# Layer-1 attention value product: wider moving window over a flat, zero-filled value buffer, with a new rotation of the general PSUM banks

A Trainium2 kernel in raw Bass, reviewed for correctness before it was run.

## The reference

~~~python
import numpy as np
import jax
import jax.numpy as jnp
def _softmax(x, axis=-1):
    return jax.nn.softmax(x, axis=axis)
def _gelu(x):
    return jax.nn.gelu(x, approximate=True)
def _silu(x):
    return jax.nn.silu(x)
def _sigmoid(x):
    return jax.nn.sigmoid(x)
def _layernorm(x, axis=-1, eps=1e-05):
    m = jnp.mean(x, axis=axis, keepdims=True)
    v = jnp.var(x, axis=axis, keepdims=True)
    return (x - m) / jnp.sqrt(v + eps)
def _scatter_add(tgt, idx, src, axis=0):
    return tgt.at[idx].add(src)
def _segment_sum(src, seg, n):
    return jax.ops.segment_sum(src, seg, n)
kernel_name = 'mk_flamingo_gated_d2_seqx_r8_8b016d'
def setup_inputs(seed: int=0):
    np.random.seed(seed)
    _w = jnp.asarray
    def _rec_inputs():
        import jax
        import jax.numpy as jnp
        _rk = jax.random.key(seed)
        x = -0.0002928 + 1 * jax.random.normal(jax.random.fold_in(_rk, 1), (32, 128, 128), jnp.float32)
        _lenS = 128 - jax.random.randint(jax.random.fold_in(_rk, 7), (32,), 0, max(1, 128 // 4) + 1, jnp.int32)
        _lenS2 = 77 - jax.random.randint(jax.random.fold_in(_rk, 8), (32,), 0, max(1, 77 // 4) + 1, jnp.int32)
        _ctx_1024P = jax.random.normal(jax.random.fold_in(_rk, 11), (32, 16, 128), jnp.float32)
        _ctx_1024c = jax.random.dirichlet(jax.random.fold_in(_rk, 511), 0.3 * jnp.ones((16,), jnp.float32), (32, 77))
        _ctx_1024t = jnp.einsum('bsk,bkd->bsd', _ctx_1024c, _ctx_1024P)
        _ctx_1024t = _ctx_1024t * jax.lax.rsqrt(jnp.mean(jnp.square(_ctx_1024t)) + 1e-12) * 0.953939
        ctx_1024 = -1.52775e-05 + 0.999936 * (_ctx_1024t + 0.3 * jax.random.normal(jax.random.fold_in(_rk, 611), (32, 77, 128), jnp.float32))
        _g = jax.random.normal(jax.random.fold_in(_rk, 9001), (2, 2), jnp.float32)
        _g = jnp.sign(_g) * jnp.maximum(jnp.abs(_g), 1.0) + (_g == 0) * 1.0
        g_xattn = _g[0]
        g_ffn = _g[1]
        return (x, ctx_1024, g_xattn, g_ffn)
    x, ctx_1024, g_xattn, g_ffn = _rec_inputs()
    def _L0_xattn_setup():
        import jax, jax.numpy as jnp
        import numpy as np
        DIM = 128
        NUM_HEADS = 8
        HEAD_DIM = 64
        INNER = NUM_HEADS * HEAD_DIM
        key = jax.random.key(seed)
        ks = jax.random.split(key, 7)
        B, N, M = (8, 64, 512)
        x = jax.random.normal(ks[0], (B, N, DIM), dtype=jnp.float32)
        context = jax.random.normal(ks[1], (B, M, DIM), dtype=jnp.float32)
        s_in = 1.0 / np.sqrt(DIM)
        s_inner = 1.0 / np.sqrt(INNER)
        Wq = jax.random.normal(ks[2], (DIM, INNER), dtype=jnp.float32) * s_in
        Wk = jax.random.normal(ks[3], (DIM, INNER), dtype=jnp.float32) * s_in
        Wv = jax.random.normal(ks[4], (DIM, INNER), dtype=jnp.float32) * s_in
        Wo = jax.random.normal(ks[5], (INNER, DIM), dtype=jnp.float32) * s_inner
        bo = jax.random.normal(ks[6], (DIM,), dtype=jnp.float32) * 0.01
        return {'x': x, 'context': context, 'Wq': Wq, 'Wk': Wk, 'Wv': Wv, 'Wo': Wo, 'bo': bo}
    _L0_xattn_all = _L0_xattn_setup()
    _L0_xattn_in = {k: v for k, v in _L0_xattn_all.items() if k in ('Wq', 'Wk', 'Wv', 'Wo', 'bo')}
    del _L0_xattn_all
    def _L0_ffn_setup():
        import jax, jax.numpy as jnp
        import numpy as np
        D, H, N, K = (128, 256, 8, 2)
        B, S = (4, 256)
        key = jax.random.key(seed)
        ks = jax.random.split(key, 4)
        x = jax.random.normal(ks[0], (B, S, D), dtype=jnp.float32)
        Wr = jax.random.normal(ks[1], (N, D), dtype=jnp.float32) / np.sqrt(D)
        br = jnp.zeros((N,), jnp.float32)
        Wl1 = jax.random.normal(ks[2], (N, D, 2 * H), dtype=jnp.float32) / np.sqrt(D)
        bl1 = jnp.zeros((N, 2 * H), jnp.float32)
        Wl2 = jax.random.normal(ks[3], (N, H, D), dtype=jnp.float32) / np.sqrt(H)
        bl2 = jnp.zeros((N, D), jnp.float32)
        biases_N = jnp.zeros((N,), jnp.float32)
        return {'x': x, 'Wr': Wr, 'br': br, 'Wl1': Wl1, 'bl1': bl1, 'Wl2': Wl2, 'bl2': bl2, 'biases_N': biases_N}
    _L0_ffn_all = _L0_ffn_setup()
    _L0_ffn_in = {k: v for k, v in _L0_ffn_all.items() if k in ('Wr', 'br', 'Wl1', 'bl1', 'Wl2', 'bl2', 'biases_N')}
    del _L0_ffn_all
    def _L1_xattn_setup():
        import jax, jax.numpy as jnp
        import numpy as np
        D_MODEL = 128
        N_HEADS = 16
        D_K = D_MODEL // N_HEADS
        SCALE = float(np.sqrt(D_K))
        key = jax.random.key(seed)
        ks = jax.random.split(key, 11)
        B, L, D = (2, 256, D_MODEL)
        s = 1.0 / np.sqrt(D)
        inp = {'q': jax.random.normal(ks[0], (B, L, D), dtype=jnp.float32), 'k': jax.random.normal(ks[1], (B, L, D), dtype=jnp.float32), 'v': jax.random.normal(ks[2], (B, L, D), dtype=jnp.float32), 'Wq': jax.random.normal(ks[3], (D, D), dtype=jnp.float32) * s, 'bq': jnp.zeros((D,), dtype=jnp.float32), 'Wk': jax.random.normal(ks[4], (D, D), dtype=jnp.float32) * s, 'bk': jnp.zeros((D,), dtype=jnp.float32), 'Wv': jax.random.normal(ks[5], (D, D), dtype=jnp.float32) * s, 'bv': jnp.zeros((D,), dtype=jnp.float32), 'Wo': jax.random.normal(ks[6], (D, D), dtype=jnp.float32) * s, 'bo': jnp.zeros((D,), dtype=jnp.float32)}
        return inp
    _L1_xattn_all = _L1_xattn_setup()
    _L1_xattn_in = {k: v for k, v in _L1_xattn_all.items() if k in ('Wq', 'bq', 'Wk', 'bk', 'Wv', 'bv', 'Wo', 'bo')}
    del _L1_xattn_all
    def _L1_ffn_setup():
        import jax, jax.numpy as jnp
        import numpy as np
        HIDDEN = 128
        NUM_EXPERTS = 8
        TOP_K = 2
        key = jax.random.key(seed)
        k_x, k_r, k_w1, k_w2 = jax.random.split(key, 4)
        x = jax.random.normal(k_x, (4, 256, HIDDEN), dtype=jnp.float32)
        router_w = jax.random.normal(k_r, (NUM_EXPERTS, HIDDEN), dtype=jnp.float32) * HIDDEN ** (-0.5)
        w1 = jax.random.normal(k_w1, (NUM_EXPERTS, HIDDEN, 2 * HIDDEN), dtype=jnp.float32) * HIDDEN ** (-0.5)
        w2 = jax.random.normal(k_w2, (NUM_EXPERTS, 2 * HIDDEN, HIDDEN), dtype=jnp.float32) * (2 * HIDDEN) ** (-0.5)
        return {'x': x, 'router_w': router_w, 'w1': w1, 'w2': w2}
    _L1_ffn_all = _L1_ffn_setup()
    _L1_ffn_in = {k: v for k, v in _L1_ffn_all.items() if k in ('router_w', 'w1', 'w2')}
    del _L1_ffn_all
    return {'x': x, 'ctx_1024': ctx_1024, 'g_xattn': g_xattn, 'g_ffn': g_ffn, 'L0_xattn_Wq': _L0_xattn_in['Wq'], 'L0_xattn_Wk': _L0_xattn_in['Wk'], 'L0_xattn_Wv': _L0_xattn_in['Wv'], 'L0_xattn_Wo': _L0_xattn_in['Wo'], 'L0_xattn_bo': _L0_xattn_in['bo'], 'L0_ffn_Wr': _L0_ffn_in['Wr'], 'L0_ffn_br': _L0_ffn_in['br'], 'L0_ffn_Wl1': _L0_ffn_in['Wl1'], 'L0_ffn_bl1': _L0_ffn_in['bl1'], 'L0_ffn_Wl2': _L0_ffn_in['Wl2'], 'L0_ffn_bl2': _L0_ffn_in['bl2'], 'L0_ffn_biases_N': _L0_ffn_in['biases_N'], 'L1_xattn_Wq': _L1_xattn_in['Wq'], 'L1_xattn_bq': _L1_xattn_in['bq'], 'L1_xattn_Wk': _L1_xattn_in['Wk'], 'L1_xattn_bk': _L1_xattn_in['bk'], 'L1_xattn_Wv': _L1_xattn_in['Wv'], 'L1_xattn_bv': _L1_xattn_in['bv'], 'L1_xattn_Wo': _L1_xattn_in['Wo'], 'L1_xattn_bo': _L1_xattn_in['bo'], 'L1_ffn_router_w': _L1_ffn_in['router_w'], 'L1_ffn_w1': _L1_ffn_in['w1'], 'L1_ffn_w2': _L1_ffn_in['w2']}
def reference(x, ctx_1024, g_xattn, g_ffn, L0_xattn_Wq, L0_xattn_Wk, L0_xattn_Wv, L0_xattn_Wo, L0_xattn_bo, L0_ffn_Wr, L0_ffn_br, L0_ffn_Wl1, L0_ffn_bl1, L0_ffn_Wl2, L0_ffn_bl2, L0_ffn_biases_N, L1_xattn_Wq, L1_xattn_bq, L1_xattn_Wk, L1_xattn_bk, L1_xattn_Wv, L1_xattn_bv, L1_xattn_Wo, L1_xattn_bo, L1_ffn_router_w, L1_ffn_w1, L1_ffn_w2):
    import jax
    import jax.numpy as jnp
    def _L0_xattn_ref(x, context, Wq, Wk, Wv, Wo, bo):
        import jax, jax.numpy as jnp
        import numpy as np
        DIM = 128
        NUM_HEADS = 8
        HEAD_DIM = 64
        INNER = NUM_HEADS * HEAD_DIM
        B, N, _ = x.shape
        M = context.shape[1]
        scale = HEAD_DIM ** (-0.5)
        q = (x @ Wq).reshape(B, N, NUM_HEADS, HEAD_DIM).transpose(0, 2, 1, 3)
        k = (context @ Wk).reshape(B, M, NUM_HEADS, HEAD_DIM).transpose(0, 2, 1, 3)
        v = (context @ Wv).reshape(B, M, NUM_HEADS, HEAD_DIM).transpose(0, 2, 1, 3)
        attn = jax.nn.softmax(jnp.einsum('bhnd,bhmd->bhnm', q, k) * scale, axis=-1)
        out = jnp.einsum('bhnm,bhmd->bhnd', attn, v)
        out = out.transpose(0, 2, 1, 3).reshape(B, N, INNER)
        return out @ Wo + bo
    def _L0_ffn_ref(x, Wr, br, Wl1, bl1, Wl2, bl2, biases_N):
        import jax, jax.numpy as jnp
        import numpy as np
        D, H, N, K = (128, 256, 8, 2)
        B, S = (4, 256)
        Bb, Ss, Dd = x.shape
        scores_BSN = jnp.einsum('bsd,nd->bsn', x, Wr) + br
        w_BSN = jax.nn.softmax(scores_BSN, axis=-1)
        _, idx_BSK = jax.lax.top_k(scores_BSN + biases_N[None, None, :], K)
        val_BSK = jnp.take_along_axis(w_BSN, idx_BSK, axis=-1)
        val_BSK = val_BSK / jnp.sum(val_BSK, axis=-1, keepdims=True)
        M = Bb * Ss
        x_MD = x.reshape(M, Dd)
        idx_MK = idx_BSK.reshape(M, K)
        val_MK = val_BSK.reshape(M, K)
        h_NM2H = jnp.einsum('md,ndh->nmh', x_MD, Wl1) + bl1[:, None, :]
        a_NMH, b_NMH = (h_NM2H[..., :H], h_NM2H[..., H:])
        y_NMD = jnp.einsum('nmh,nhd->nmd', jax.nn.silu(a_NMH) * b_NMH, Wl2) + bl2[:, None, :]
        ew_MN = jnp.zeros((M, N), x.dtype)
        ew_MN = ew_MN.at[jnp.arange(M)[:, None], idx_MK].set(val_MK)
        y_MD = jnp.einsum('mn,nmd->md', ew_MN, y_NMD)
        return y_MD.reshape(Bb, Ss, Dd)
    def _L1_xattn_ref(q, k, v, Wq, bq, Wk, bk, Wv, bv, Wo, bo):
        import jax, jax.numpy as jnp
        import numpy as np
        D_MODEL = 128
        N_HEADS = 16
        D_K = D_MODEL // N_HEADS
        SCALE = float(np.sqrt(D_K))
        B, L, D = q.shape
        H, Dk = (N_HEADS, D_K)
        def proj(x, W, b):
            y = x @ W + b
            return y.reshape(B, -1, H, Dk).transpose(0, 2, 1, 3)
        qh = proj(q, Wq, bq)
        kh = proj(k, Wk, bk)
        vh = proj(v, Wv, bv)
        scores = jnp.einsum('bhqd,bhkd->bhqk', qh, kh) / SCALE
        attn = jax.nn.softmax(scores, axis=-1)
        out = jnp.einsum('bhqk,bhkd->bhqd', attn, vh)
        out = out.transpose(0, 2, 1, 3).reshape(B, -1, D)
        return out @ Wo + bo
    def _L1_ffn_ref(x, router_w, w1, w2):
        import jax, jax.numpy as jnp
        import numpy as np
        HIDDEN = 128
        NUM_EXPERTS = 8
        TOP_K = 2
        bsz, seq, hidden = x.shape
        tokens = x.reshape(-1, hidden)
        logits = tokens @ router_w.T
        topk_vals, topk_idx = jax.lax.top_k(logits, TOP_K)
        weights = jax.nn.softmax(topk_vals, axis=-1)
        h = jnp.einsum('td,edf->etf', tokens, w1)
        h = jax.nn.gelu(h, approximate=False)
        out_all = jnp.einsum('etf,efd->etd', h, w2)
        out_ted = jnp.transpose(out_all, (1, 0, 2))
        gathered = jnp.take_along_axis(out_ted, topk_idx[:, :, None], axis=1)
        output = jnp.sum(weights[:, :, None] * gathered, axis=1)
        return output.reshape(bsz, seq, hidden)
    x = x + jnp.tanh(g_xattn[0]) * _L0_xattn_ref(_layernorm(x, axis=-1), ctx_1024, L0_xattn_Wq, L0_xattn_Wk, L0_xattn_Wv, L0_xattn_Wo, L0_xattn_bo)
    x = x + jnp.tanh(g_ffn[0]) * _L0_ffn_ref(_layernorm(x, axis=-1), L0_ffn_Wr, L0_ffn_br, L0_ffn_Wl1, L0_ffn_bl1, L0_ffn_Wl2, L0_ffn_bl2, L0_ffn_biases_N)
    x = x + jnp.tanh(g_xattn[1]) * _L1_xattn_ref(_layernorm(x, axis=-1), ctx_1024, ctx_1024, L1_xattn_Wq, L1_xattn_bq, L1_xattn_Wk, L1_xattn_bk, L1_xattn_Wv, L1_xattn_bv, L1_xattn_Wo, L1_xattn_bo)
    x = x + jnp.tanh(g_ffn[1]) * _L1_ffn_ref(_layernorm(x, axis=-1), L1_ffn_router_w, L1_ffn_w1, L1_ffn_w2)
    return x
_drawn_inputs = setup_inputs
def setup_inputs(seed=0):
    import zlib
    import numpy as np
    out = dict(_drawn_inputs(seed))
    spreads = {'g_ffn': (-1.0, 0.6),
     'L0_ffn_br': (0.0, 0.1),
     'L0_ffn_bl1': (0.0, 0.1),
     'L0_ffn_bl2': (0.0, 0.1),
     'L0_ffn_biases_N': (0.0, 0.1),
     'L1_xattn_bq': (0.0, 0.1),
     'L1_xattn_bk': (0.0, 0.8),
     'L1_xattn_bv': (0.0, 0.1),
     'L1_xattn_bo': (0.0, 0.1)}
    factors = {}
    for name, (base, spread) in spreads.items():
        noise = np.random.default_rng([zlib.crc32(name.encode()), seed]).standard_normal(out[name].shape)
        drawn = base * np.exp(spread * noise) if base else spread * noise
        out[name] = jnp.asarray(drawn.astype(out[name].dtype))
    for name, factor in factors.items():
        out[name] = (out[name] * factor).astype(out[name].dtype)
    return out
~~~

## The kernel before

This version passed the check below.

Parts that the change does not touch are left out, as marked.

~~~python
from contextlib import ExitStack
import concourse.bass as bass
from concourse import mybir
ALU = mybir.AluOpType
ACT = mybir.ActivationFunctionType
AX = mybir.AxisListType
F32 = mybir.dt.float32
F32R = mybir.dt.float32r
U32 = mybir.dt.uint32
P = 128
EPS = 1e-5
PSUM_BANK = 512
PSUM_BANKS = 8
class Lane:
    def __init__(self, name, counts, semaphore):
        self.name, self.counts, self.semaphore = name, counts, semaphore
        self.steps, self.waited = [], {}
    def wait(self, *tickets):
        for ticket in tickets:
            if ticket is not None and self.waited.get(ticket[0], 0) < ticket[1]:
                self.waited[ticket[0]] = ticket[1]
                self.steps.append(("wait", *ticket, 0))
    def run(self, emit, *tickets, signal=None, by=1):
# ... lines 24 to 27 left out
        self.semaphore(signal)
        self.counts[signal] = self.counts.get(signal, 0) + by
        return signal, self.counts[signal]
    def play(self, eng):
        for kind, what, arg, by in self.steps:
            if kind == "wait":
                eng.wait_ge(self.semaphore(what), arg)
            else:
                ins = what(eng)
                if arg is not None:
                    ins.then_inc(self.semaphore(arg), by)
def flamingo_two_layers(nc, a, out):
    x_dram, ctx_dram = a["x"], a["ctx_1024"]
    NSEQ, SEQ, D = x_dram.shape
    _, NKEY, _ = ctx_dram.shape
    INNER0 = a["L0_xattn_Wq"].shape[1]
    NEXP, _, TWOH0 = a["L0_ffn_Wl1"].shape
    HID1 = a["L1_ffn_w1"].shape[2]
    DK0, DK1 = 64, 8
    NH0, NH1 = INNER0 // DK0, D // DK1
    HALVES1 = NH1 // 8
    GS = 4
    NG = NSEQ // GS
    GT = GS * SEQ
    GK = GS * NKEY
    CTX_ROWS = NSEQ * NKEY
    CTX_BLOCKS = (CTX_ROWS + P - 1) // P
    ROW1 = 32
    UH = 8
    UNIT_ROWS = UH * NKEY
    CHUNKS = (UNIT_ROWS + P - 1) // P
    chunk_rows = [min(P, UNIT_ROWS - c * P) for c in range(CHUNKS)]
    chunk_key = [c * P % NKEY for c in range(CHUNKS)]
    REP = max(k + n for k, n in zip(chunk_key, chunk_rows))
    REP_COPIES = (REP + NKEY - 1) // NKEY
    assert SEQ == P and D == P and GT == PSUM_BANK and NH0 == UH and NH1 == 2 * UH
    assert TWOH0 == 4 * P and HID1 == 2 * P and NEXP == 8
    with ExitStack() as stack:
        def sbuf(name, shape, dt=F32):
            return stack.enter_context(nc.sbuf_tensor(name, shape, dt))
        semaphores = {}
        def semaphore(name):
            if name not in semaphores:
                semaphores[name] = stack.enter_context(nc.semaphore(name))
            return semaphores[name]
        counts = {}
        sync = Lane("sync", counts, semaphore)
        pe = Lane("pe", counts, semaphore)
        act = Lane("act", counts, semaphore)
        dve = Lane("dve", counts, semaphore)
        pool = Lane("pool", counts, semaphore)
        def load(lane, dst, src, name, scattered=False):
            return lane.run(lambda e: e.dma_start(dst, src, allow_slow_non_contiguous=scattered),
                            signal="in_" + name, by=16)
        x_res = sbuf("x_res", [P, NSEQ, D])
        ident = sbuf("ident", [P, P])
        iota8 = sbuf("iota8", [P, NEXP])
        head_mask = sbuf("head_mask", [P, 4])
        gates_raw = sbuf("gates_raw", [P, 4])
        gates = sbuf("gates", [P, 4])
# ... lines 88 to 117 left out
        xt_l = sbuf("xt_l", [P, 2, GT], F32R)
        row_head = sbuf("row_head", [P, CHUNKS, UH])
        prob = sbuf("prob", [P, 2, UH, NKEY])
        prob_t = sbuf("prob_t", [P, 2, UH, SEQ])
        row_max = sbuf("row_max", [P, 2, UH])
        inv_sum = sbuf("inv_sum", [P, 2, NH1])
        row_sum = sbuf("row_sum", [P, 2, UH])
        o_sb = sbuf("o_sb", [P, 2, D])
        o_t = sbuf("o_t", [P, 2, SEQ])
        scores = sbuf("scores", [P, 2, GS, NEXP])
        ranked = sbuf("ranked", [P, 2, GS, NEXP])
        top_val = sbuf("top_val", [P, 2, GS, 8])
        top_idx = sbuf("top_idx", [P, 2, GS, 8], U32)
        top_idf = sbuf("top_idf", [P, 2, GS, 2])
        hot1 = sbuf("hot1", [P, 2, GS, NEXP])
        hot2 = sbuf("hot2", [P, 2, GS, NEXP])
        hot_d = sbuf("hot_d", [P, 2, GS, NEXP])
        hot_s = sbuf("hot_s", [P, 2, GS, NEXP])
        lead = sbuf("lead", [P, 2, GS])
        lead_w = sbuf("lead_w", [P, 2, GS])
        ew = sbuf("ew", [P, 2, GS, 32])
        ew_t = sbuf("ew_t", [P, 2, P])
        acted = sbuf("acted", [P, 2, 2, GT])
        hidden = sbuf("hidden", [P, 2, 2, GT])
        up_raw = sbuf("up_raw", [P, 2, TWOH0])
        with nc.sbuf_tensor("ctx_raw", [P, 2 * GS * NH0 * NKEY + CTX_BLOCKS * D], F32) as ctx_raw:
            ctx_stage = ctx_raw[:, 2 * GS * NH0 * NKEY:].rearrange("p (n d) -> p n d", d=D)
        layer0_only = ExitStack()
        k0_t = layer0_only.enter_context(nc.sbuf_tensor("k0_t", [P, 2, 2, GS, NH0, NKEY], F32R))
        vo0 = layer0_only.enter_context(nc.sbuf_tensor("vo0", [NKEY, 2, NH0, D], F32))
        layer0_only.close()
        q1_t = sbuf("q1_t", [P, 2, 2, GT], F32R)
        k1_t = sbuf("k1_t", [P, 2, 2, GK], F32R)
        k1_diag = sbuf("k1_diag", [P, 2, 2, GS, 4, NKEY], F32R)
        v1_rows = sbuf("v1_rows", [P, 2, HALVES1, CHUNKS, UH, DK1 + 1])
        ctx_rep = sbuf("ctx_rep", [P, 2, REP_COPIES, NKEY])
        v1_raw = sbuf("v1_raw", [P, CHUNKS, HALVES1, UH, DK1])
        prob_extra = sbuf("prob_extra", [P, UH, NKEY])
        banks = stack.enter_context(nc.psum_tensor("banks", [P, PSUM_BANKS, PSUM_BANK], F32))
        def past(tickets, n, *rest, first=None):
            return first if n < 0 else tickets[(n, *rest) if rest else n]
        def split_weight(lane, name, stage, hi, lo, *after):
            th = lane.run(lambda e: e.tensor_copy(hi, stage), *after, signal=name + "_hi")
            return lane.run(lambda e: e.tensor_tensor(lo, stage, hi.bitcast(F32), ALU.subtract), th,
                            signal=name + "_lo")
        raw = [view[:, i, j, :] for view in (acted, hidden) for i in (0, 1) for j in (0, 1)]
        t_ctx = []
        ctx_flat = ctx_dram.rearrange("b k d -> (b k) d")
        full_blocks = CTX_ROWS // P
        t_x = []
        xg = x_dram.rearrange("b p d -> p b d")
        t_x.append(load(sync, x_res[:, 0:GS, :], xg[:, 0:GS, :], "x0"))
        t_ctx_full = load(act, ctx_stage[:, 0:full_blocks, :],
                          ctx_flat[0:full_blocks * P, :].rearrange("(n p) d -> p n d", p=P), "ctx")
        tail = CTX_ROWS - full_blocks * P
        t_ctx_tail = load(act, ctx_stage[0:tail, full_blocks, :], ctx_flat[full_blocks * P:, :], "ctx_tail")
        raw_w = {}
        t_raw = {}
        for slot, (name, src) in enumerate((("wk0", a["L0_xattn_Wk"]), ("wq0", a["L0_xattn_Wq"]),
                                            ("wv0", a["L0_xattn_Wv"]))):
            raw_w[name] = raw[slot]
# ... lines 179 to 202 left out
        t_rh = pool.run(lambda e: e.affine_select(
            out=rh, in_=rh, compare_op=ALU.is_ge, fill=0.0, base=0, pattern=[[P, CHUNKS], [-NKEY, UH]],
            channel_multiplier=1), t_rh, signal="row_head")
        t_row_head = pool.run(lambda e: e.affine_select(
            out=rh, in_=rh, compare_op=ALU.is_ge, fill=0.0, base=NKEY - 1, pattern=[[-P, CHUNKS], [NKEY, UH]],
            channel_multiplier=-1), t_rh, signal="row_head")
        hm = head_mask[:, :]
        t_mask = pool.run(lambda e: e.memset(hm, 1.0), signal="head_mask")
        for i in range(4):
            q = head_mask[ROW1 * i:ROW1 * (i + 1), :]
            t_q = pool.run(lambda e, q=q: e.affine_select(
                out=q, in_=q, compare_op=ALU.is_ge, fill=0.0, base=0, pattern=[[-DK1, 4]], channel_multiplier=1),
                t_mask, signal="head_mask_part")
            t_mask_last = pool.run(lambda e, q=q: e.affine_select(
                out=q, in_=q, compare_op=ALU.is_ge, fill=0.0, base=DK1 - 1, pattern=[[DK1, 4]],
                channel_multiplier=-1), t_q, signal="head_mask_part")
        t_mask = t_mask_last
# ... lines 220 to 229 left out
        GEN = [6, 7]
        bank_free = {n: None for n in range(PSUM_BANKS)}
        gen_turn = [0]
        def gen_bank():
            n = GEN[gen_turn[0] % len(GEN)]
            gen_turn[0] += 1
            return n, bank_free[n]
        t_ctx_t = []
        for first in range(0, CTX_BLOCKS, 4):
            n, free = gen_bank()
            last = min(first + 4, CTX_BLOCKS)
            for j in range(first, last):
                rows = min(P, CTX_ROWS - j * P)
                t = pe.run(lambda e, j=j, rows=rows, n=n, first=first: e.transpose(
                    banks[:, n, (j - first) * P:(j - first) * P + rows], ctx_stage[0:rows, j, :],
                    ident[0:rows, 0:rows]), free, t_ident, t_ctx_full, t_ctx_tail,
                    signal="ctx_transposed" if j == last - 1 else None)
            c0, c1 = first * P, min(last * P, CTX_ROWS)
            th = act.run(lambda e, n=n, c0=c0, c1=c1: e.activation(ctx_th[:, c0:c1], banks[:, n, 0:c1 - c0],
                                                                   ACT.Copy), t, signal="ctx_th")
# ... lines 250 to 259 left out
        for slot, name in ((5, "wk0"), (6, "wq0"), (7, "wv0")):
            n, free = gen_bank()
            w_t[name] = raw[slot]
            for blk in range(INNER0 // P):
                t = pe.run(lambda e, n=n, name=name, blk=blk: e.transpose(
                    banks[:, n, blk * P:(blk + 1) * P], raw_w[name][:, blk * P:(blk + 1) * P], ident[:, :]),
                    t_raw[name], t_ident, free, signal="weight_transposed")
# ... lines 267 to 274 left out
        def head_products(name, left, right, hi, lo, *after):
            for k in (0, 1):
                n, free = gen_bank()
                rows = slice(DK0 * k, DK0 * (k + 1))
                for blk in range(NH0 // 2):
                    t = pe.run(lambda e, n=n, blk=blk, rows=rows: e.matmul(
                        banks[:, n, blk * D:(blk + 1) * D], left(rows, blk), right(rows, blk),
                        start=True, stop=True, tile_position=(rows.start, 0)), free, *after,
                        signal=name + "_product")
                src = banks[:, n, :].rearrange("p (h d) -> p h d", d=D)
# ... lines 285 to 287 left out
                t_w[name] = bank_free[n] = dve.run(lambda e, src=src, mine=mine: e.tensor_tensor(
                    mine(lo), src, mine(hi).bitcast(F32), ALU.subtract), t, signal=name + "_lo")
        block_of = lambda v: (lambda rows, blk: v[rows, blk * P:(blk + 1) * P])
        head_products("wqk", block_of(w_t["wk0"]), block_of(w_t["wq0"]), wqk_h, wqk_l, t_w["wq0"], t_w["wk0"])
        head_products("wvo", block_of(w_t["wv0"]), lambda rows, blk: raw_w["wo0"][rows, blk, :], wvo_h, wvo_l,
                      t_w["wv0"], t_raw["wo0"])
        def split_layer1_attention_weights():
# ... lines 295 to 318 left out
        def load_expert(layer, e8):
            width = TWOH0 if layer == 0 else HID1
            slot = e8 % 2
            stage = up_raw[:, slot, 0:width]
            src = (a["L0_ffn_Wl1"] if layer == 0 else a["L1_ffn_w1"])[e8]
            t_in = sync.run(lambda e: e.dma_start(stage, src), up_raw_free.get(slot), signal=f"in_up_slot{slot}",
                            by=16)
            t_up[layer, e8] = up_raw_free[slot] = split_weight(
                pool, "up_split", stage, up_h[:, e8, 0:width], up_l[:, e8, 0:width], t_in, up_read.get(e8))
        x_ready = {b: t_x[b // GS] for b in range(NSEQ)}
        x_read = {b: None for b in range(NSEQ)}
# ... lines 330 to 353 left out
                    ALU.subtract, ALU.mult), norm_ready[s], ln_free[s], x_ready[b], signal="ln_out")
                x_read[b] = t
            norm_ready[s] = t
        def transpose_norm(s):
            t_norm = norm_ready[s]
            n, free = gen_bank()
            for j in range(GS):
                t = pe.run(lambda e, j=j: e.transpose(banks[:, n, j * P:(j + 1) * P], x_norm[:, s, j, :],
                                                      ident[:, :]), t_norm, free, t_ident,
                           signal="ln_transposed" if j == GS - 1 else None)
            ln_free[s] = t
            t_h = act.run(lambda e: e.activation(xt_h[:, s, :], banks[:, n, :], ACT.Copy), t, xt_done[s],
                          signal="xt_h")
            t_l = dve.run(lambda e: e.tensor_tensor(xt_l[:, s, :], banks[:, n, :], xt_h[:, s, :].bitcast(F32),
                                                    ALU.subtract), t_h, xt_done[s], signal="xt_l")
            bank_free[n] = t_l
            xt_ready[s] = (t_h, t_l)
        norm_ready = {}
        ln_free = {0: None, 1: None}
        def three_pass(outp, wh, wl, xh, xl, tickets, signal):
            pe.run(lambda e: e.matmul(outp, wh, xh, start=True, stop=False), *tickets)
            pe.run(lambda e: e.matmul(outp, wl, xh, start=False, stop=False))
            return pe.run(lambda e: e.matmul(outp, wh, xl, start=False, stop=True), signal=signal)
        S_BANK = (0, 1)
        PT_BANK = (2, 3)
        O_BANK = 4
        ATTENTION_GEN = (5, 6, 7)
        qk_free = {0: t_ctx_all_transposed}
        def attention(layer):
            DK = (DK0, DK1)[layer]
            NH = (NH0, NH1)[layer]
            DV1 = DK + 1
            HALVES = NH // UH
            SCALE = float(DK) ** -0.5
            PROB_RING = (2, 3)[layer]
            PROB_LAG = (1, 2)[layer]
            def prob_of(u):
                return prob_extra[:, :, :] if u % PROB_RING == 2 else prob[:, u % PROB_RING, :, :]
            units = [(b, h) for b in range(NSEQ) for h in range(HALVES)]
            q_ready, k_ready, v_ready = {}, {}, {}
            scores_done = {}
            pv_done, prob_t_read = {}, {}
            exp_done, pt_done, pt_copied, norm_done, ot_ready, y_done = {}, {}, {}, {}, {}, {}
            ot_read = {}
            v_read, rep_ready = {}, {}
            t_v1_ones = None
            last_unit = lambda b: b * HALVES + HALVES - 1
            slot_of = {}
            def q_task(g):
                s = slot_of[g]
                n, free = gen_bank()
                old = past(scores_done, last_unit(g * GS - GS - 1) if g >= 2 else -1, first=qk_free[layer])
                t = three_pass(banks[:, n, :], wq1_h[:, :], wq1_l[:, :], xt_h[:, s, :], xt_l[:, s, :],
                               (free, *xt_ready[s], t_w["wq1"]), "q_proj")
# ... lines 408 to 415 left out
            def k0_task(g, head):
                c0 = g * GK
                n, free = gen_bank()
                old = past(scores_done, last_unit(g * GS - GS - 1) if g >= 2 else -1,
                           first=None if g == 0 else qk_free[layer])
                t = three_pass(banks[:, n, 0:GK], wqk_h[:, head, :], wqk_l[:, head, :],
                               ctx_th[:, c0:c0 + GK], ctx_tl[:, c0:c0 + GK],
# ... lines 423 to 430 left out
            def k1_task(g):
                c0 = g * GK
                n, free = gen_bank()
                t = three_pass(banks[:, n, 0:GK], wk1_h[:, :], wk1_l[:, :],
                               ctx_th[:, c0:c0 + GK], ctx_tl[:, c0:c0 + GK],
                               (free, ctx_ready(c0 + GK), t_w["wk1"]), "k_proj")
                old = past(k_ready, g - 2, first=qk_free[layer])
                t = act.run(lambda e: e.activation(k1_t[:, g % 2, 0, :], banks[:, n, 0:GK], ACT.Identity,
                                                   bias=bk1[:, 0:1]), t, old, t_bqkv1, signal="k_t")
# ... lines 440 to 443 left out
            def k1_diag_task(g, j):
                k_ready[g] = pool.run(lambda e: e.tensor_tensor(
# ... lines 446 to 449 left out
                    k_ready[g, "plain"], t_mask, past(scores_done, last_unit(g * GS - GS - 1) if g >= 2 else -1,
                                                      first=qk_free[layer]), signal="k1_diag")
            def repeat_ctx(b):
                rep, c0 = ctx_rep[:, b % 2, :, :], b * NKEY
                once = lambda v: v[:, c0:c0 + NKEY].bitcast(F32).unsqueeze(1).to_broadcast([P, REP_COPIES, NKEY])
                rep_ready[b] = pool.run(lambda e: e.tensor_tensor(rep, once(ctx_th), once(ctx_tl), ALU.add),
                                        ctx_ready(c0 + NKEY), past(v_read, b - 2, first=qk_free[1]), signal="ctx_rep")
            def v_proj(b):
                c0 = b * NKEY
# ... lines 459 to 466 left out
                        t = act.run(lambda e, n=n, four=four: e.activation(
                            four(vo0[:, b % 2, :, :]), banks[0:NKEY, n, :], ACT.Copy), t, old, signal="v")
                        bank_free[n] = t
                else:
                    rep = ctx_rep[:, b % 2, :, :]
                    for chunks in (range(0, 4), range(4, CHUNKS)):
                        n, free = gen_bank()
                        for c in chunks:
                            t = pe.run(lambda e, c=c, n=n: e.matmul(
                                banks[0:chunk_rows[c], n, c % 4 * D:(c % 4 + 1) * D],
                                rep.rearrange("p r n -> p (r n)")[:, chunk_key[c]:chunk_key[c] + chunk_rows[c]],
                                wv1[:, :], start=True, stop=True), free, rep_ready[b], t_wv1,
                                signal="v_proj" if c == chunks[-1] else None)
                        v_read[b] = t
                        rows, k = chunk_rows[chunks[0]], len(chunks)
                        raw_v = v1_raw[0:rows, chunks[0]:chunks[-1] + 1, :, :, :]
                        flat = raw_v.rearrange("p c t h d -> p (c t h d)")
                        bank_free[n] = t = act.run(lambda e, n=n, flat=flat, rows=rows, k=k: e.activation(
                            flat, banks[0:rows, n, 0:k * D], ACT.Copy), t,
                            v_ready[b - 1] if b else qk_free[1], signal="v1_raw")
                        for half in range(HALVES):
                            dst = v1_rows[0:rows, b % 2, half, chunks[0]:chunks[-1] + 1, :, 0:DK]
                            mask = row_head[0:rows, chunks[0]:chunks[-1] + 1, :].unsqueeze(3).to_broadcast(
                                [rows, k, UH, DK])
                            t = pool.run(lambda e, dst=dst, raw_v=raw_v, mask=mask, half=half: e.tensor_tensor(
                                dst, raw_v[:, :, half, :, :], mask, ALU.mult), t if half == 0 else None, old,
                                qk_free[1] if b < 2 else None, signal="v1")
                v_ready[b] = t
            def score(u):
                b, half = units[u]
                g, j = b // GS, b % GS
                tok = slice(j * SEQ, (j + 1) * SEQ)
                free = [bank_free[n] for n in S_BANK]
                if layer == 0:
                    s = slot_of[g]
                    passes = [(xt_h, 0, 0), (xt_h, 0, 1), (xt_h, 1, 0), (xt_h, 1, 1), (xt_l, 0, 0), (xt_l, 0, 1)]
                    for i, (q, k_part, k) in enumerate(passes):
                        t = pe.run(lambda e, q=q, k_part=k_part, k=k, i=i: e.matmul(
                            banks[:, S_BANK[k], 0:4 * NKEY], q[:, s, tok],
                            k0_t[:, g % 2, k_part, j, 4 * k:4 * k + 4, :].rearrange("p h n -> p (h n)"),
                            start=i < 2, stop=i >= 4),
                            *xt_ready[s], k_ready[g], *free, signal="scores" if i == 5 else None)
                    xt_done[s] = t
                else:
                    passes = [(0, 0, 0), (0, 0, 1), (0, 1, 0), (0, 1, 1), (1, 0, 0), (1, 0, 1)]
                    for i, (q_part, k_part, k) in enumerate(passes):
                        row = ROW1 * (2 * half + k)
                        t = pe.run(lambda e, q_part=q_part, k_part=k_part, k=k, row=row: e.matmul(
                            banks[:, S_BANK[k], 0:4 * NKEY], q1_t[row:row + ROW1, g % 2, q_part, tok],
                            k1_diag[row:row + ROW1, g % 2, k_part, j, :, :].rearrange("p h n -> p (h n)"),
                            start=(q_part, k_part) == (0, 0), stop=q_part == 1, tile_position=(row, 0)),
                            q_ready[g], k_ready[g], *free, signal="scores" if i == 5 else None)
                scores_done[u] = t
# ... lines 520 to 523 left out
                t = dve.run(lambda e: e.tensor_tensor(
                    p_view, s_view, m_view.unsqueeze(3).to_broadcast([P, 2, 4, NKEY]), ALU.subtract), t,
                    past(pt_done, u - PROB_RING), qk_free[1] if layer == 1 and u == 2 else None, signal="shifted")
                for n in S_BANK:
                    bank_free[n] = t
                exp_done[u] = act.run(lambda e: e.activation(prob_of(u), prob_of(u), ACT.Exp, scale=SCALE), t, signal="exp")
            def divide(u):
                pv, sums, inv = prob[:, u % 2, :, :], row_sum[:, u % 2, :], inv_sum[:, u % 2, 0:UH]
                t = dve.run(lambda e: e.tensor_reduce(sums, pv, AX.X, ALU.add), exp_done[u], signal="row_sum")
                t = dve.run(lambda e: e.reciprocal(inv, sums), t, past(exp_done, u - 2), signal="inv_sum")
                exp_done[u] = pool.run(lambda e: e.tensor_tensor(
                    pv, pv, inv.unsqueeze(2).to_broadcast([P, UH, NKEY]), ALU.mult), t, signal="divided")
            def transpose_prob1(u):
                flat = prob_of(u).rearrange("p h n -> p (h n)")
                for k, chunks in enumerate((range(0, 4), range(4, CHUNKS))):
                    rows = chunk_rows[chunks[0]]
                    for c in chunks:
                        t = pe.run(lambda e, c=c, k=k: e.transpose(
                            banks[0:chunk_rows[c], PT_BANK[k], c % 4 * SEQ:(c % 4 + 1) * SEQ],
                            flat[:, c * P:c * P + chunk_rows[c]], ident[:, :]),
                            exp_done[u], bank_free[PT_BANK[k]],
                            signal="prob_transposed" if c == chunks[-1] else None)
                    dst = prob_t[0:rows, u % 2, chunks[0]:chunks[-1] + 1, :].rearrange("p s n -> p (s n)")
                    src = banks[0:rows, PT_BANK[k], 0:len(chunks) * SEQ]
                    pt_copied[u, k] = bank_free[PT_BANK[k]] = act.run(lambda e, dst=dst, src=src: e.activation(
                        dst, src, ACT.Copy), t, past(pv_done, u - 2), signal="prob_t_act")
                pt_done[u] = t
            def transpose_prob0(u):
                for k in (0, 1):
                    for place in range(4):
                        t = pe.run(lambda e, k=k, place=place: e.transpose(
                            banks[0:NKEY, PT_BANK[k], place * SEQ:(place + 1) * SEQ],
                            prob[:, u % 2, 4 * k + place, :], ident[:, :]),
                            exp_done[u], bank_free[PT_BANK[k]],
                            signal="prob_transposed" if place == 3 else None)
                    dst = prob_t[0:NKEY, u % 2, 4 * k:4 * k + 4, :].rearrange("p s n -> p (s n)")
                    if k == 0 or u % 4 > 0:
                        pt_copied[u, k] = act.run(lambda e, dst=dst, k=k: e.activation(
                            dst, banks[0:NKEY, PT_BANK[k], :], ACT.Copy), t, past(pv_done, u - 2), signal="prob_t_act")
                    else:
                        pt_copied[u, k] = dve.run(lambda e, dst=dst, k=k: e.tensor_copy(
                            dst, banks[0:NKEY, PT_BANK[k], :]), t, past(pv_done, u - 2), signal="prob_t_dve")
                    bank_free[PT_BANK[k]] = pt_copied[u, k]
                pt_done[u] = t
            def weigh_values0(b):
                n = O_BANK
                for head in range(NH0):
                    t = pe.run(lambda e, head=head: e.matmul(
                        banks[:, n, 0:D], prob_t[0:NKEY, b % 2, head, :], vo0[:, b % 2, head, :],
                        start=head == 0, stop=head == NH0 - 1),
                        pt_copied[b, 0], pt_copied[b, 1], v_ready[b], bank_free[n],
                        signal="pv" if head == NH0 - 1 else None)
                pv_done[b] = t
                add_bias(b)
                x_ready[b] = bank_free[n] = dve.run(lambda e: e.scalar_tensor_tensor(
                    x_res[:, b, :], banks[:, n, 0:D], gates[:, 0:1], x_res[:, b, :], ALU.mult, ALU.add), t,
                    x_ready[b], t_g0, signal="x_attn")
            def add_bias(b):
                x_ready[b] = pool.run(lambda e: e.tensor_tensor(x_res[:, b, :], x_res[:, b, :], bo[layer][:, :],
                                                                ALU.add), x_read[b], t_bo[layer], signal="x_bias")
            def weigh_values1(u):
                b, half = units[u]
                s = b % 2
                unit_v = v1_rows[:, s, half, :, :, :].rearrange("p c h d -> p c (h d)")
                width = UH * DV1
                for c in range(CHUNKS):
                    rows = chunk_rows[c]
                    t = pe.run(lambda e, c=c, rows=rows: e.matmul(
                        banks[:, O_BANK, half * width:(half + 1) * width], prob_t[0:rows, u % 2, c, :],
                        unit_v[0:rows, c, :], start=c == 0, stop=c == CHUNKS - 1),
                        pt_copied[u, 0], pt_copied[u, 1], v_ready[b], t_v1_ones, bank_free[O_BANK],
                        signal="pv" if c == CHUNKS - 1 else None)
                pv_done[u] = t
                if half < HALVES - 1:
                    return
                o_view = banks[:, O_BANK, 0:NH * DV1].rearrange("p (h d) -> p h d", d=DV1)
                inv = inv_sum[:, s, :]
                dst = o_sb[:, s, :].rearrange("p (h d) -> p h d", d=DK)
                t = dve.run(lambda e: e.reciprocal(inv, o_view[:, :, DK]), t, signal="inv_sum")
                norm_done[b] = bank_free[O_BANK] = dve.run(lambda e: e.tensor_tensor(
                    dst, o_view[:, :, 0:DK], inv.unsqueeze(2).to_broadcast([P, NH, DK]), ALU.mult), t,
                    past(ot_read, b - 2), signal="o_norm")
            def transpose_o(b):
                n, free = gen_bank()
                ot_read[b] = t = pe.run(lambda e: e.transpose(banks[:, n, 0:P], o_sb[:, b % 2, :], ident[:, :]),
                                        norm_done[b], free, signal="o_transposed")
                ot_ready[b] = bank_free[n] = act.run(lambda e: e.activation(
                    o_t[:, b % 2, :], banks[:, n, 0:P], ACT.Identity, bias=bv1[:, 0:1]), t, t_bqkv1, past(y_done, b - 2), signal="o_t")
                add_bias(b)
            def project_o(b):
                n, free = gen_bank()
                y_done[b] = t = pe.run(lambda e: e.matmul(banks[:, n, 0:D], o_t[:, b % 2, :], wo1[:, :], start=True,
                                                          stop=True), ot_ready[b], free, t_wo1, signal="y")
                x_ready[b] = bank_free[n] = dve.run(lambda e: e.scalar_tensor_tensor(
                    x_res[:, b, :], banks[:, n, 0:D], gates[:, 1:2], x_res[:, b, :],
                    ALU.mult, ALU.add), t, x_ready[b], t_g0, signal="x_attn")
            def prepare(g):
                if layer == 1 and g == 0:
                    yield set_v1_ones
                yield lambda: slot_of.__setitem__(g, layernorm_group(g))
                if layer == 0:
                    for head in range(NH0):
                        yield lambda head=head: k0_task(g, head)
                        if head == 2:
                            yield lambda: normalize(g, slot_of[g])
                        if head == 5:
                            yield lambda: transpose_norm(slot_of[g])
                else:
                    yield lambda: k1_task(g)
                    yield lambda: normalize(g, slot_of[g])
                    for j in range(GS):
                        yield lambda j=j: k1_diag_task(g, j)
                        if j == 0:
                            yield lambda: transpose_norm(slot_of[g])
                        if j == 1:
                            yield lambda: q_task(g)
            def set_v1_ones():
                nonlocal t_v1_ones
                for ring in (0, 1):
                    for half in range(HALVES):
                        ones = v1_rows[:, ring, half, :, :, DK1]
                        t_v1_ones = pool.run(lambda e, ones=ones: e.tensor_copy(ones, row_head[:, :, :]), t_row_head,
                                             qk_free[1], signal="v1_ones")
            def steps(background, tail):
                per = GS * HALVES
                U = len(units)
                GEN[:] = ATTENTION_GEN
                for u in range(U + PROB_LAG + 3):
                    if u < U:
                        b, half = units[u]
                        ahead = u if u == 0 else u + 1
                        if u == 0 or ahead % per == 0:
                            g = ahead // per + 1
                            pending = list(prepare(g)) if g < NG else list(tail) if g == NG else []
                        score(u)
                        left = per - 1 if u == 0 else per - ahead % per
                    if 0 <= u - PROB_LAG - 1 < U:
                        (weigh_values0 if layer == 0 else weigh_values1)(u - PROB_LAG - 1)
                    if u < U and half == 0 and layer == 1:
                        repeat_ctx(b)
                    if u < U and half == HALVES - 1:
                        v_proj(b)
                    if 0 <= u - PROB_LAG < U:
                        (transpose_prob0 if layer == 0 else transpose_prob1)(u - PROB_LAG)
                    if u < U and layer == 0:
                        divide(u)
                    if u < U:
                        for _ in range(-(-len(pending) // left)):
                            pending.pop(0)()
                    if background:
                        background.pop(0)()
                    if layer == 1:
                        if 0 <= u - 4 < U and units[u - 4][1] == HALVES - 1:
                            transpose_o(units[u - 4][0])
                        if 0 <= u - 5 < U and units[u - 5][1] == HALVES - 1:
                            project_o(units[u - 5][0])
                    if layer == 0 and u == U + 1:
                        qk_free[1] = pv_done[U - 1]
                    yield
            return prepare, steps
        UP_BANK = (0, 1, 2, 3)
        Y_BANK = (4, 5)
        MOE_GEN = (6, 7)
        def moe(layer):
# ... lines 688 to 745 left out
            def down_biases(g):
                s = slot_of[g]
                n, free = gen_bank()
                t = pe.run(lambda e: e.transpose(banks[:, n, 0:P], ew[:, s, :, :].rearrange("p j e -> p (j e)"),
                                                 ident[:, :]), ew_ready[g], free, signal="ew_transposed")
                ewt_read[g] = t
                t = act.run(lambda e: e.activation(ew_t[:, s, :], banks[:, n, 0:P], ACT.Copy), t, signal="ew_t")
                bank_free[n] = t
                m, free = gen_bank()
                t = pe.run(lambda e: e.matmul(banks[:, m, :], ew_t[:, s, :], down_bias[:, :, :].rearrange("p j d -> p (j d)"),
                                              start=True, stop=True), t, free, t_small["bias"],
                           signal="down_bias")
# ... lines 758 to 798 left out
            def down_proj(g, e8):
# ... lines 800 to 803 left out
                for j in range(GS):
                    for half in (0, 1):
                        t = pe.run(lambda e, j=j, half=half: e.matmul(
                            banks[:, n, j * D:(j + 1) * D], hidden[:, h, half, j * P:(j + 1) * P],
                            down[layer][:, e8, half, :], start=half == 0, stop=half == 1),
# ... lines 809 to 823 left out
            def steps(tail, expert_done):
                GEN[:] = MOE_GEN
                order = [(g, e8) for g in range(NG) for e8 in range(NEXP)]
                for i, (g, e8) in enumerate(order):
# ... lines 828 to 856 left out
        background = [lambda: load_tables(0), *[lambda e8=e8: load_expert(0, e8) for e8 in range(NEXP)],
                      split_layer1_attention_weights, lambda: load_tables(1)]
        units = [NSEQ * NH // UH for NH in (NH0, NH1)]
        moe_alone = NG * NEXP * 3
        attend = [att_steps[0](background, moe_prepare[0](0)), att_steps[1]([], moe_prepare[1](0))]
# ... lines 862 to 882 left out
        def _(eng):
            pe.play(eng)
        @block.scalar
        def _(eng):
# ... lines 887 to 893 left out
_INS = ["x", "ctx_1024", "g_xattn", "g_ffn",
# ... lines 895 to 898 left out
def kernel(**inputs):
# ... lines 900 to 905 left out
    for name in _INS:
        arr = _np.ascontiguousarray(inputs[name])
        arrays[f"in_{name}_dram"] = arr
        args[name] = nc.dram_tensor(f"in_{name}_dram", arr.shape, _mybir.dt.from_np(arr.dtype),
                                    kind="ExternalInput").ap()
    shape = arrays["in_x_dram"].shape
    out = nc.dram_tensor("out_0_dram", shape, _mybir.dt.float32, kind="ExternalOutput").ap()
# ... lines 913 to 916 left out
~~~

## The change

The layer-1 probability-times-values matmuls now stream a fixed window of 108 columns instead of the 72 a half-unit needs. `v1_rows` becomes a view of a flat buffer `v1_flat` with 36 columns of padding. A Pool memset zeroes the buffer before the ones columns are written, so every column in a window is finite. The surplus product columns land in PSUM where they are overwritten or never read. The general bank rotation of the attention phases is restarted in the order 6, 7, 5.

~~~diff
--- before.py
+++ after.py
@@ -57,8 +57,9 @@
     UNIT_ROWS = UH * NKEY
     CHUNKS = (UNIT_ROWS + P - 1) // P
     chunk_rows = [min(P, UNIT_ROWS - c * P) for c in range(CHUNKS)]
     chunk_key = [c * P % NKEY for c in range(CHUNKS)]
+    V1_WINDOW = 108
     REP = max(k + n for k, n in zip(chunk_key, chunk_rows))
     REP_COPIES = (REP + NKEY - 1) // NKEY
     assert SEQ == P and D == P and GT == PSUM_BANK and NH0 == UH and NH1 == 2 * UH
     assert TWOH0 == 4 * P and HID1 == 2 * P and NEXP == 8
@@ -148,9 +149,11 @@
         layer0_only.close()
         q1_t = sbuf("q1_t", [P, 2, 2, GT], F32R)
         k1_t = sbuf("k1_t", [P, 2, 2, GK], F32R)
         k1_diag = sbuf("k1_diag", [P, 2, 2, GS, 4, NKEY], F32R)
-        v1_rows = sbuf("v1_rows", [P, 2, HALVES1, CHUNKS, UH, DK1 + 1])
+        V1_SIZE = 2 * HALVES1 * CHUNKS * UH * (DK1 + 1)
+        v1_flat = sbuf("v1_flat", [P, V1_SIZE + V1_WINDOW - UH * (DK1 + 1)])
+        v1_rows = v1_flat[:, 0:V1_SIZE].rearrange("p (r t c h d) -> p r t c h d", r=2, t=HALVES1, c=CHUNKS, h=UH)
         ctx_rep = sbuf("ctx_rep", [P, 2, REP_COPIES, NKEY])
         v1_raw = sbuf("v1_raw", [P, CHUNKS, HALVES1, UH, DK1])
         prob_extra = sbuf("prob_extra", [P, UH, NKEY])
         banks = stack.enter_context(nc.psum_tensor("banks", [P, PSUM_BANKS, PSUM_BANK], F32))
@@ -376,9 +379,9 @@
             return pe.run(lambda e: e.matmul(outp, wh, xl, start=False, stop=True), signal=signal)
         S_BANK = (0, 1)
         PT_BANK = (2, 3)
         O_BANK = 4
-        ATTENTION_GEN = (5, 6, 7)
+        ATTENTION_GEN = (6, 7, 5)
         qk_free = {0: t_ctx_all_transposed}
         def attention(layer):
             DK = (DK0, DK1)[layer]
             NH = (NH0, NH1)[layer]
@@ -489,9 +492,9 @@
                             mask = row_head[0:rows, chunks[0]:chunks[-1] + 1, :].unsqueeze(3).to_broadcast(
                                 [rows, k, UH, DK])
                             t = pool.run(lambda e, dst=dst, raw_v=raw_v, mask=mask, half=half: e.tensor_tensor(
                                 dst, raw_v[:, :, half, :, :], mask, ALU.mult), t if half == 0 else None, old,
-                                qk_free[1] if b < 2 else None, signal="v1")
+                                t_v1_ones, signal="v1")
                 v_ready[b] = t
             def score(u):
                 b, half = units[u]
                 g, j = b // GS, b % GS
@@ -583,15 +586,15 @@
                                                                 ALU.add), x_read[b], t_bo[layer], signal="x_bias")
             def weigh_values1(u):
                 b, half = units[u]
                 s = b % 2
-                unit_v = v1_rows[:, s, half, :, :, :].rearrange("p c h d -> p c (h d)")
                 width = UH * DV1
                 for c in range(CHUNKS):
                     rows = chunk_rows[c]
-                    t = pe.run(lambda e, c=c, rows=rows: e.matmul(
-                        banks[:, O_BANK, half * width:(half + 1) * width], prob_t[0:rows, u % 2, c, :],
-                        unit_v[0:rows, c, :], start=c == 0, stop=c == CHUNKS - 1),
+                    first = ((s * HALVES + half) * CHUNKS + c) * width
+                    t = pe.run(lambda e, c=c, rows=rows, first=first: e.matmul(
+                        banks[:, O_BANK, half * width:half * width + V1_WINDOW], prob_t[0:rows, u % 2, c, :],
+                        v1_flat[0:rows, first:first + V1_WINDOW], start=c == 0, stop=c == CHUNKS - 1),
                         pt_copied[u, 0], pt_copied[u, 1], v_ready[b], t_v1_ones, bank_free[O_BANK],
                         signal="pv" if c == CHUNKS - 1 else None)
                 pv_done[u] = t
                 if half < HALVES - 1:
@@ -638,17 +641,18 @@
                         if j == 1:
                             yield lambda: q_task(g)
             def set_v1_ones():
                 nonlocal t_v1_ones
+                t = pool.run(lambda e: e.memset(v1_flat[:, :], 0.0), qk_free[1], signal="v1_zero")
                 for ring in (0, 1):
                     for half in range(HALVES):
                         ones = v1_rows[:, ring, half, :, :, DK1]
                         t_v1_ones = pool.run(lambda e, ones=ones: e.tensor_copy(ones, row_head[:, :, :]), t_row_head,
-                                             qk_free[1], signal="v1_ones")
+                                             t, signal="v1_ones")
             def steps(background, tail):
                 per = GS * HALVES
                 U = len(units)
-                GEN[:] = ATTENTION_GEN
+                GEN[:], gen_turn[0] = ATTENTION_GEN, 0
                 for u in range(U + PROB_LAG + 3):
                     if u < U:
                         b, half = units[u]
                         ahead = u if u == 0 else u + 1
~~~

## The check

The check is the build for the chip, then a run in the instruction-level simulator with its race detector on. The run must end, and the outputs must be finite and agree with the reference within bounds. The ways it can end:

A. it passes
B. a data race: two accesses to the same memory (SBUF, PSUM or DRAM) that nothing orders, a PSUM bank conflict among them
C. a semaphore race: a wait that different increments can meet, or an increment or clear that is not ordered with a wait and can change what the wait sees
D. deadlock or hang: instructions wait on each other for ever, whether the build finds the cycle, the simulator stops, or the run times out
E. NaN or inf turns up in an output or on the way
F. wrong values: finite, but they differ from the reference by more than the check allows
G. a read of memory that was never written or still holds another tile's data, or an access out of bounds
H. the build refuses the kernel: no space, an operand or instruction that the hardware rules do not allow, or a check of the builder such as low-precision accumulation
I. the chip stops the program with an error

## The review, before the run

**Geometry.** NKEY = 77 and UH = 8 give UNIT_ROWS = 616, CHUNKS = 5 and `chunk_rows` = 128, 128, 128, 128, 104. One chunk is 8·9 = 72 columns, one half is 360, one ring is 720, and V1_SIZE is 1440. The last window starts at 1368 and ends at 1476, which is exactly the allocated width. No access goes out of bounds.

**PSUM bank 4.** Half 0 writes columns 0:108 and half 1 writes 72:180. Half 1 begins with `start=c == 0`, so it overwrites the surplus in 72:108 and leaves the data in 0:72. PE writes land in order. DVE reads only 0:144, after half 1's "pv". The next batch waits for `bank_free[O_BANK]`. Safe.

**Uninitialised reads.** The window of chunk 3 uses 128 rows and reaches chunk 4, where `v_proj` writes only 104 rows. The memset covers the other rows and the padding. PE waits for `t_v1_ones`, which follows the memset. Safe.

**Memset, ones, values.** The ones copies wait for `t`, and the "v1" products wait for `t_v1_ones`. All three are on Pool with semaphore waits. The memset waits for `qk_free[1]`, so the layer-0 overlay is dead by then. Safe.

**Space.** The layer-1 overlay grows from about 45,464 to 45,608 bytes per partition. `k0_t` plus `vo0` already take 47,616 there, so the peak should not move.

**Bank rotation.** The set 5, 6, 7 is unchanged and every use takes its ticket from `bank_free`. Restarting the turn changes only timing.

**Reads of `v1_flat` across the ring boundary.** This place deserves the least trust. The surplus 36 columns are the start of whatever follows the chunk.
- Chunks 0 to 3 read the next chunk of the same half. Chunk 4 of half 0 reads half 1 of the same ring. Both are covered by `v_ready[b]`.
- With s = 1, half 1, chunk 4, the window reaches the padding, which nobody rewrites.
- With s = 0, half 1, chunk 4, `first` = 648 and the window is 648:756. Columns 720:756 are ring 1, half 0, chunk 0, heads 0 to 3. They belong to batch b+1.

Batch 1 gives the dates. `v_proj(1)` is emitted at step u = 3. Its Pool product for chunks 0 to 3, half 0, writes those columns on all 128 rows. `weigh_values1(u - PROB_LAG - 1)` handles unit 1, that is batch 0 half 1, at step 4, and reads them on rows 0:104.

PE waits there for `pt_copied[u, 0], pt_copied[u, 1], v_ready[b], t_v1_ones, bank_free[O_BANK]`. `v_ready[0]` is a lower count of "v1" than batch 1's products. The `pt_copied` tickets come from ACT after its `v1_raw` copies, but they do not wait for Pool's use of those copies.

The opposite order is missing too. `v_proj(1)` cannot wait for `pv_done[1]`, because that ticket does not exist until step 4. The definition of `old` is not shown, but it can only name earlier units.

Indirect paths fail as well:
- `score(4)` needs only `k_ready[0]`.
- `repeat_ctx(2)` comes after the weighing in step 4.
- In later batches, the "x_bias" add emitted in `transpose_o` follows the Pool products. Its DVE consumer in `project_o` is emitted after the weighing.
- At the group boundary, `score(16)` waits for the last "k1_diag", emitted at step 14. `v_proj(7)` is at step 15, and unit 13 reads at step 16.

So a Pool write and a PE read of the same SBUF bytes are unordered for every even batch with a successor. The old slice stopped at 72 columns and never crossed.

**Numerics.** Those bytes feed only PSUM columns 144:180, which nothing reads, and both old and new contents are finite. The output would be right, so only the race detector objects.

Chances: A 9, B 84, C 1, D 1, E 1, F 1, G 1, H 2, I 0.

Forecast: B.

## The result

The version failed with a data race.

~~~text
RaceCondition: Single-core race (core 0)
READ(v1_flat) without proper synchronization with prior op WRITE(v1_flat) which is Pool instruction #237, but this READ is only synchronized with Pool instructions through #236.
Prior Instruction I-12832 :  PL TensorTensor wait:S[v1_raw]>=3 out=[dt.float32@v1_flat_set+720:[[1476, 128], [9, 32], [1, 8]]] in=[dt.float32@v1_raw_set:[[640, 128], [128, 4], [1, 64]], dt.float32@row_head_set:[[40, 128], [1, 32], [0, 8]]] op=AluOpType.mult  update:S[v1]++1
Current Instruction I-3570 :  PE Matmult out=[dt.float32@banks_set+2120:[[4096, 128], [1, 108]]] in=[dt.float32@v1_flat_set+648:[[1476, 104], [1, 108]], dt.float32@prob_t_set+1536:[[2048, 104], [1, 128]]] start_tensor_calc=False stop_tensor_calc=True tile_size=(128, 128) tile_position=(0, 0)  update:S[pv]++1
~~~

## The repair

A later version passed the same check. Against the failing version:

~~~diff
--- before.py
+++ after.py
@@ -145,20 +145,20 @@
             ctx_stage = ctx_raw[:, 2 * GS * NH0 * NKEY:].rearrange("p (n d) -> p n d", d=D)
         layer0_only = ExitStack()
         k0_t = layer0_only.enter_context(nc.sbuf_tensor("k0_t", [P, 2, 2, GS, NH0, NKEY], F32R))
         vo0 = layer0_only.enter_context(nc.sbuf_tensor("vo0", [NKEY, 2, NH0, D], F32))
         layer0_only.close()
         q1_t = sbuf("q1_t", [P, 2, 2, GT], F32R)
         k1_t = sbuf("k1_t", [P, 2, 2, GK], F32R)
         k1_diag = sbuf("k1_diag", [P, 2, 2, GS, 4, NKEY], F32R)
         V1_SIZE = 2 * HALVES1 * CHUNKS * UH * (DK1 + 1)
-        v1_flat = sbuf("v1_flat", [P, V1_SIZE + V1_WINDOW - UH * (DK1 + 1)])
-        v1_rows = v1_flat[:, 0:V1_SIZE].rearrange("p (r t c h d) -> p r t c h d", r=2, t=HALVES1, c=CHUNKS, h=UH)
+        v1_flat = sbuf("v1_flat", [P, V1_SIZE])
+        v1_rows = v1_flat[:, :].rearrange("p (r t c h d) -> p r t c h d", r=2, t=HALVES1, c=CHUNKS, h=UH)
         ctx_rep = sbuf("ctx_rep", [P, 2, REP_COPIES, NKEY])
         v1_raw = sbuf("v1_raw", [P, CHUNKS, HALVES1, UH, DK1])
         prob_extra = sbuf("prob_extra", [P, UH, NKEY])
         banks = stack.enter_context(nc.psum_tensor("banks", [P, PSUM_BANKS, PSUM_BANK], F32))
         def past(tickets, n, *rest, first=None):
             return first if n < 0 else tickets[(n, *rest) if rest else n]
         def split_weight(lane, name, stage, hi, lo, *after):
             th = lane.run(lambda e: e.tensor_copy(hi, stage), *after, signal=name + "_hi")
             return lane.run(lambda e: e.tensor_tensor(lo, stage, hi.bitcast(F32), ALU.subtract), th,
@@ -585,21 +585,22 @@
                 x_ready[b] = pool.run(lambda e: e.tensor_tensor(x_res[:, b, :], x_res[:, b, :], bo[layer][:, :],
                                                                 ALU.add), x_read[b], t_bo[layer], signal="x_bias")
             def weigh_values1(u):
                 b, half = units[u]
                 s = b % 2
                 width = UH * DV1
                 for c in range(CHUNKS):
                     rows = chunk_rows[c]
                     first = ((s * HALVES + half) * CHUNKS + c) * width
-                    t = pe.run(lambda e, c=c, rows=rows, first=first: e.matmul(
-                        banks[:, O_BANK, half * width:half * width + V1_WINDOW], prob_t[0:rows, u % 2, c, :],
-                        v1_flat[0:rows, first:first + V1_WINDOW], start=c == 0, stop=c == CHUNKS - 1),
+                    cols = width if (half, c) == (HALVES - 1, CHUNKS - 1) else V1_WINDOW
+                    t = pe.run(lambda e, c=c, rows=rows, first=first, cols=cols: e.matmul(
+                        banks[:, O_BANK, half * width:half * width + cols], prob_t[0:rows, u % 2, c, :],
+                        v1_flat[0:rows, first:first + cols], start=c == 0, stop=c == CHUNKS - 1),
                         pt_copied[u, 0], pt_copied[u, 1], v_ready[b], t_v1_ones, bank_free[O_BANK],
                         signal="pv" if c == CHUNKS - 1 else None)
                 pv_done[u] = t
                 if half < HALVES - 1:
                     return
                 o_view = banks[:, O_BANK, 0:NH * DV1].rearrange("p (h d) -> p h d", d=DV1)
                 inv = inv_sum[:, s, :]
                 dst = o_sb[:, s, :].rearrange("p (h d) -> p h d", d=DK)
                 t = dve.run(lambda e: e.reciprocal(inv, o_view[:, :, DK]), t, signal="inv_sum")
~~~

## Which parts matter

Each of these was run through the same check:

- only the part of the repair at lines 154 to 155 (from `v1_flat = sbuf("v1_flat", [P, V1_SIZE + V1_WINDOW - UH * (DK1 + 1)])`) of the failing version: was refused by the build ("IndexError: slice (Some(1368), Some(1476), None) for dimension 1 is out of range [0, 1440] for [128, 1440] /   line 886, in flamingo_two_layers: @block.tensor /   line 888, in _: pe.play(eng)")
- only the part of the repair at lines 594 to 596 (from `t = pe.run(lambda e, c=c, rows=rows, first=first: e.matmul(`) of the failing version: passed the check

## Why

**The fault.** The read window in `weigh_values1` became 108 columns wide, while a chunk of one half-unit is 8·9 = 72 columns. The extra 36 columns belong to whatever lies next in `v1_flat`. The wait list `pt_copied[u, 0], pt_copied[u, 1], v_ready[b], t_v1_ones, bank_free[O_BANK]` still holds no ticket for batch b+1's values.

For s = 0, half 1, chunk 4, `first` is ((0·2 + 1)·5 + 4)·72 = 648, so the read spans 648:756. Ring 0 ends at 720. Columns 720:756 are heads 0 to 3 of ring 1, half 0, chunk 0, which hold batch b+1's data.

**The two instructions in the message.**
- The read is at `v1_flat_set+648`, 104 rows by 108 columns. Its output offset 2120 is 4·512 + 72: bank 4, half 1. Its `prob_t` offset 1536 is 1024 + 512: odd unit, chunk 4.
- The write is at `v1_flat_set+720`, 32 runs of 8: four chunks of eight heads. It waits for `v1_raw` at 3. Each `v_proj` gives two `v1_raw` increments, so the third is batch 1's first copy. This is batch 1's product for chunks 0 to 3, half 0.
- The read is batch 0's. A later even batch waits on a `v_ready` that comes after this write in Pool order, so it would be synchronised past #237.

**The order.** With `PROB_LAG` 2, `v_proj(1)` is emitted at step 3 and `weigh_values1(1)` at step 4. `v_ready[0]` is the fourth "v1" increment by the lines shown, and the write makes the fifth.

By the lines shown, the Pool instruction just before that write is `repeat_ctx(1)` from step 2. PE waits for it through `rep_ready[b]` in `v_proj(1)`. That fits "only synchronized with Pool instructions through #236". Nothing makes PE wait for #237 before this read, and nothing makes #237 wait for PE's read.

**The repair.** The lines that cure it are `cols = width if (half, c) == (HALVES - 1, CHUNKS - 1) else V1_WINDOW` and the two uses of `cols`. This part alone passed the check.

The last chunk of half 1 now reads 72 columns and stops at its ring's end. Every other wide window stays in its ring; chunk 4 of half 0 reaches half 1 of the same batch, which `v_ready[b]` covers. The conflicting access no longer exists, so this is a cure and not a silencing.

The smaller allocation is tidying. Alone it was refused by the build, because the uncut window for s = 1 asks for 1368:1476 of 1440 columns. Once the last window is cut, nothing reads the padding.

The zeroing memset, the `t_v1_ones` wait, the bank order 6, 7, 5 and the reset of `gen_turn` all stay in the passing version and have nothing to do with the race.

**Not settled.** The tool reported one pair. That the windows of later even batches also reach the next batch's values follows from the same arithmetic, and the lines shown give no order there either, but no run shows that they race. Some lines around `v_proj` and the layer norm are left out, so naming #236 as `repeat_ctx(1)` rests on the printed lines.

## On a chip

By the code, probably only the checker objects: the racing columns feed only PSUM columns 144:180 of bank 4, while `o_view` reads 0:144, and in `lhsT.T @ rhs` an output column depends only on the same column of the moving operand. The skill's overview of the architecture does call unsynchronised concurrent access to one memory a real hazard, and nothing shown ran this version on a chip.

## The review in hindsight

The review forecast B and named the exact pair. The deciding step was to ask, for each window, what the surplus 36 columns hold: "With s = 0, half 1, chunk 4, `first` = 648 and the window is 648:756." It then dated both sides, with `v_proj(1)` at step 3 and unit 1's weighing at step 4, and went through the PE wait list. The tool's offsets 648 and 720 and the 104 rows are those of the review.

It also separated the race from the numerics, noting that nothing reads PSUM columns 144:180. The code shown bears that out; the message shown reports the race and says nothing of the values.

One small looseness: "`score(4)` needs only `k_ready[0]`" omits the `q_ready[g]` and `*free` tickets in the same wait list. Those should have been closed as possible indirect paths. The tool's bound at #236 shows that they give no ordering with the write. The claim about every even batch agrees with the lines shown but goes further than the single pair reported.

## What to carry to other kernels

When an access is widened past the data it needs, list for each index what the surplus bytes are and who writes them, especially at the end of each ring slot. A wait list written for the narrow slice may not cover the writer of the surplus bytes, and that writer's waits may not cover the wider read. Surplus data that is finite and never used is still a read, and the race detector judges it by address. Cutting the window at the slot's end was enough here; zero-filling and padding made the data finite and the access in bounds but ordered nothing against the next slot's writer.
